# A change to a kernel

A Trainium2 kernel in Tile for eight cores. Each change is traced through the code before it is run; then its result is given, and at the end why.

## The inputs

From the reference program:

~~~python
kernel_name = 'mk_conv_attn_hybrid_d2_conv_nchw768_r2_1fb899'
~~~

The reference program's inputs, by name, type and shape, before any split over the cores:

~~~text
x: bfloat16 [8, 384, 32, 32]
L0_conv_conv_w: bfloat16 [384, 412]
L0_conv_conv_b: bfloat16 [384]
L1_attn_Wq: bfloat16 [384, 384]
L1_attn_Wk: bfloat16 [384, 384]
L1_attn_Wv: bfloat16 [384, 384]
L1_attn_Wo: bfloat16 [384, 384]
L1_attn_bo: bfloat16 [384]
L1_ffn_in_weight: bfloat16 [1536, 384]
L1_ffn_in_bias: bfloat16 [1536]
L1_ffn_out_weight: bfloat16 [1536, 384]
~~~

## The kernel

This version passes the check below. Parts that the changes do not touch are left out, as marked.

~~~python
from contextlib import ExitStack
from concourse import mybir
import concourse.bass as bass
from concourse.libnrt import (
    PhysicalAddress,
    get_dma_mask_from_physical,
    logical_to_physical_core_id,
)
BF = mybir.dt.bfloat16
F32 = mybir.dt.float32
ALU = mybir.AluOpType
AF = mybir.ActivationFunctionType
AX = mybir.AxisListType
ET = mybir.EngineType
N = 1024
C = 384
# ... lines 17 to 19 left out
QW = 256
SENDS = [(0, 512), (512, 256), (768, 256)]
def input_shard_spec():
    return {"x": (("core_a", "core_b", "hbm"), None, None, None)}
def _ap(view, offset, dims):
    return bass.AP(view.tensor, view.offset + offset, [list(view.ap[0])] + dims)
def kernel(tc, ins, outs):
# ... lines 27 to 30 left out
    V, S, G, PE, SP = nc.vector, nc.scalar, nc.gpsimd, nc.tensor, nc.sync
    with (
        tc.sbuf_pool(name="const", bufs=1) as cp,
        tc.sbuf_pool(name="acts", bufs=1) as ap_,
        tc.sbuf_pool(name="work", bufs=2) as wp,
        tc.sbuf_pool(name="pT", bufs=8) as pp,
        tc.psum_pool(name="ring", bufs=3) as rp,
        tc.psum_pool(name="acc", bufs=1) as accp,
        ExitStack() as es,
    ):
        def ring(dt=F32, name="ring"):
            return rp.tile([128, 2, 512 if dt == F32 else 1024], dt, name=name, tag="ring")
        def bank(tag, dt=F32):
            return accp.tile([128, 512 if dt == F32 else 1024], dt, name=tag, tag=tag)
        pro = ExitStack()
        scr = pro.enter_context(tc.sbuf_pool(name="scr", bufs=1))
        S.preload_act_table_set("natural_log_exp_and_others")
        xs = scr.tile([128, 3, N], BF, name="xs")
        SP.dma_start(out=xs[:, 0], in_=x[:, 0])
        S.dma_start(out=xs[:, 1], in_=x[:, 1])
        SP.dma_start(out=xs[:, 2], in_=x[:, 2])
        wc_nat = scr.tile([128, 3, C + 28], BF, name="wc_nat")
        SP.dma_start(out=wc_nat[:], in_=ins["L0_conv_conv_w"].rearrange("(m p) c -> p m c", p=128))
        w_nat = {}
        for nm in ("Wq", "Wk", "Wv"):
            w_nat[nm] = scr.tile([128, 3, C], BF, name=f"{nm}_nat")
            SP.dma_start(out=w_nat[nm][:], in_=ins[f"L1_attn_{nm}"].rearrange("(m p) c -> p m c", p=128))
        bias_nat = cp.tile([18, 128], BF, name="bias_nat")
        SP.dma_start(out=bias_nat[0:3], in_=ins["L0_conv_conv_b"].rearrange("(m p) -> m p", p=128))
        SP.dma_start(out=bias_nat[3:6], in_=ins["L1_attn_bo"].rearrange("(m p) -> m p", p=128))
        SP.dma_start(out=bias_nat[6:18], in_=ins["L1_ffn_in_bias"].rearrange("(m p) -> m p", p=128))
        idf = scr.tile([128, 128], F32, name="idf")
        G.memset(idf[:], 0.0)
        G.affine_select(out=idf[:], in_=idf[:], pattern=[[-1, 128]], compare_op=ALU.not_equal,
                        fill=1.0, base=0, channel_multiplier=1)
        ident = cp.tile([128, 128], BF, name="ident")
        G.tensor_copy(out=ident[:], in_=idf[:])
        gind = scr.tile([128, 3, 32], F32, name="gind")
        G.memset(gind[:], 1.0 / 12)
        for j in range(3):
            G.affine_select(out=gind[:, j], in_=gind[:, j], pattern=[[-12, 32]], compare_op=ALU.is_ge,
                            fill=0.0, base=128 * j, channel_multiplier=1)
            G.affine_select(out=gind[:, j], in_=gind[:, j], pattern=[[12, 32]], compare_op=ALU.is_ge,
                            fill=0.0, base=11 - 128 * j, channel_multiplier=-1)
        gindT = scr.tile([32, C], F32, name="gindT")
        G.memset(gindT[:], 1.0)
        G.affine_select(out=gindT[:], in_=gindT[:], pattern=[[1, C]], compare_op=ALU.is_ge,
                        fill=0.0, base=0, channel_multiplier=-12)
        G.affine_select(out=gindT[:], in_=gindT[:], pattern=[[-1, C]], compare_op=ALU.is_ge,
                        fill=0.0, base=11, channel_multiplier=12)
        mean_w = cp.tile([128, 128], BF, name="mean_w")
        G.memset(mean_w[:], 1.0 / C)
        ones_w = cp.tile([128, 128], BF, name="ones_w")
        G.memset(ones_w[:], 1.0)
        mask = cp.tile([128, 32], BF, name="mask")
        maskf = cp.tile([128, 32], F32, name="maskf")
        G.memset(maskf[:], 0.0)
        for q in range(4):
            G.affine_select(out=maskf[:], in_=maskf[:], pattern=[[-1, 32]], compare_op=ALU.not_equal,
                            fill=1.0, base=-32 * q, channel_multiplier=1)
        G.tensor_copy(out=mask[:], in_=maskf[:])
        fpad = scr.tile([128, 3, 38, 38], BF, name="fpad")
        G.memset(fpad[:, :, 0:3, :], 0.0)
        G.memset(fpad[:, :, 35:38, :], 0.0)
        G.memset(fpad[:, :, 3:35, 0:3], 0.0)
        G.memset(fpad[:, :, 3:35, 35:38], 0.0)
        invf = scr.tile([28, 104 + N + 104], BF, name="invf")
        G.memset(invf[:, 0:104], 0.0)
        G.memset(invf[:, 104 + N:], 0.0)
        def transpose_w_pe(src):
            pt = ring(BF, "ptw")
            for m in range(3):
                for j in range(3):
                    col = (j % 2) * C + m * 128
                    PE.transpose(pt[:, j // 2, col:col + 128], src[:, m, j * 128:(j + 1) * 128], ident[:])
            return pt
        def ptw_a(dst, pt, cpy):
            cpy(out=dst[:, 0:2, :], in_=pt[:, 0, 0:2 * C].rearrange("p (j c) -> p j c", j=2))
        def ptw_b(dst, pt, cpy):
            cpy(out=dst[:, 2, :], in_=pt[:, 1, 0:C])
        def row_sums(w, m, rs):
            junk = wp.tile([128, C], BF, name="junk", tag="junk")
            S.activation(out=junk[:], in_=w[:, m, :], func=AF.Copy, scale=-1.0 / C, accum_out=rs[:, m:m + 1])
        ms = es.enter_context(tc.manual_schedule(engines={ET.PE, ET.Activation, ET.DVE}))
        st = wp.tile([128, 3, 2, 6], F32, name="st")
        mv = wp.tile([128, 3, 2], F32, name="mv")
        for j in (0, 2):
            for hh in range(2):
                V.bn_stats(out=st[:, j, hh, :], in_=xs[:, j, hh * 512:(hh + 1) * 512])
            V.bn_aggr(out=mv[:, j, :], in_=st[:, j].rearrange("p a b -> p (a b)"))
        junkx = scr.tile([128, N], BF, name="junkx")
        junky = scr.tile([128, N], BF, name="junky")
        S.activation(out=junkx[:], in_=xs[:, 1], func=AF.Square, scale=1.0 / 32, accum_out=mv[:, 1, 1:2])
        S.activation(out=junky[:], in_=xs[:, 1], func=AF.Copy, scale=1.0 / 1024, accum_out=mv[:, 1, 0:1])
        sq = wp.tile([128, 2], F32, name="sq")
        m02 = mv[:, 0:3:2, :]
        V.tensor_mul(out=sq[:], in0=m02[:, :, 0], in1=m02[:, :, 0])
        V.tensor_add(out=m02[:, :, 1], in0=m02[:, :, 1], in1=sq[:])
        wcT = scr.tile([128, 3, C], BF, name="wcT")
        ptw = transpose_w_pe(wc_nat)
        pg = bank("fb")
        for j in (1, 0, 2):
            PE.matmul(pg[0:32, 0:2], lhsT=gind[:, j, :], rhs=mv[:, j, :], start=(j == 1), stop=(j == 2))
        rsum = {}
        for nm in ("Wq", "Wk", "Wv"):
# ... lines 136 to 159 stand in the diff
        wccT = scr.tile([28, C], BF, name="wccT")
        pb2 = bank("pvden", BF)
# ... lines 162 to 174 stand in the diff
        t8 = scr.tile([128, 8, 28, 8], BF, name="t8")
        t4 = scr.tile([128, 8, 28, 4], BF, name="t4")
        mk = mask[:]
        def gram(bb):
            pgm = ring(F32, "pgm")
            b0 = 2 * bb
            for b2 in range(2):
                for j in range(3):
                    for q in range(4):
                        r = 4 * (b0 + b2) + q
                        PE.matmul(pgm[32 * q:32 * q + 32, b2, 0:266], lhsT=fpad[:, j, 3 + r, 3:35],
# ... lines 186 to 198 stand in the diff
        gram(0)
        gram(1)
        pn = ring(F32, "pn")
        for hh in range(2):
            for j in range(3):
                PE.matmul(pn[0:28, hh, :], lhsT=ones_w[:, 0:28], rhs=f2[:, j, hh * 512:(hh + 1) * 512], start=(j == 0), stop=(j == 2))
# ... lines 205 to 215 stand in the diff
        iv = invf[0:1, :]
        for fam, (off, step) in enumerate(((-99, 33), (-96, 32), (-93, 31), (-3, 1))):
            SP.dma_start(out=invs[7 * fam:7 * fam + 7, :],
                         in_=bass.AP(iv.tensor, iv.offset + 104 + off, [list(iv.ap[0]), [step, 7], [1, N]]))
        wo_nat = cp.tile([128, 3, C], BF, name="Wo_nat")
        SP.dma_start(out=wo_nat[:], in_=ins["L1_attn_Wo"].rearrange("(m p) c -> p m c", p=128))
        win_nat = cp.tile([128, 12, C], BF, name="win_nat")
        SP.dma_start(out=win_nat[:], in_=ins["L1_ffn_in_weight"].rearrange("(m p) c -> p m c", p=128))
# ... lines 224 to 254 stand in the diff
                    PE.matmul(pc[0:28, (b % 4) * 128:(b % 4 + 1) * 128], lhsT=t4[:, b, :, q], rhs=ident[:],
# ... lines 256 to 265 stand in the diff
                S.activation(out=tsq[:, m, hs], in_=t[:, m, hs], func=AF.Square)
        def ln_stats(pm, p2, src, srcsq):
            for j in range(3):
                PE.matmul(pm, lhsT=mean_w[:], rhs=src(j), start=(j == 0), stop=(j == 2))
            for j in range(3):
                PE.matmul(p2, lhsT=mean_w[:], rhs=srcsq(j), start=(j == 0), stop=(j == 2))
        def ln_var(pm, p2, w, mu_sq):
            mu = wp.tile([128, w], F32, name="ln_mu", tag=f"ln_mu{w}")
            mu_sq(mu[:], pm)
            V.scalar_tensor_tensor(out=mu[:], in0=p2, scalar=1e-5, in1=mu[:], op0=ALU.add, op1=ALU.subtract)
            V.tensor_scalar_max(out=mu[:], in0=mu[:], scalar1=1e-5)
            return mu
        def ln_rstd(dst, mu):
            S.activation(out=mu[:], in_=mu[:], func=AF.Ln)
            S.activation(out=dst, in_=mu[:], func=AF.Exp, scale=-0.5)
        def sq_act(o, i):
# ... lines 282 to 288 stand in the diff
        vv = ap_.tile([128, 8, C], BF, name="vv")
        rT = wp.tile([128, 8], F32, name="rT")
        def proj_qk(dst, nm, m, hh, ps):
            hs = slice(hh * 512, (hh + 1) * 512)
            for j in range(3):
                PE.matmul(ps, lhsT=wT[nm][:, j, m * 128:(m + 1) * 128], rhs=t[:, j, hs], start=(j == 0), stop=(j == 2))
            V.tensor_mul(out=dst[:, m, hs], in0=ps, in1=rstd[:, hs])
# ... lines 296 to 302 stand in the diff
            V.tensor_copy(out=rT[:, 4 * hh:4 * hh + 4], in_=pr[:, 4 * hh:4 * hh + 4])
# ... lines 304 to 314 stand in the diff
        winT = cp.tile([128, 3, HID], BF, name="winT")
        WoT = cp.tile([128, 3, C], BF, name="WoT")
        def scores(c, g, kp):
            units = []
            for hp in range(2):
                units.append(ring(F32, "s"))
            for k2 in range(2):
                kb = 2 * kp + k2
                for h in range(4):
                    PE.matmul(units[h // 2][:, h % 2, k2 * QW:(k2 + 1) * QW],
                              lhsT=kT[32 * h:32 * h + 32, g, kb * 128:(kb + 1) * 128],
                              rhs=qT[32 * h:32 * h + 32, g, c * QW:(c + 1) * QW], start=True, stop=True,
                              tile_position=(32 * h, 0))
            return units
        def exps(units):
            pts = []
            for u in units:
                pt = pp.tile([128, 2, 2, QW], BF, name="pt", tag="pt")
                S.activation(out=pt[:].rearrange("p h k q -> p h (k q)"), in_=u[:], func=AF.Exp, scale=SCALE)
                pts.append(pt)
            return pts
        def pvden(acc, g, kp, pts):
            for k2 in range(2):
                kb = 2 * kp + k2
                for h in range(4):
                    PE.matmul(acc[32 * h:32 * h + 32, 0:QW], lhsT=vv[:, kb, (4 * g + h) * 32:(4 * g + h + 1) * 32],
                              rhs=pts[h // 2][:, h % 2, k2, :], start=(kb == 0), stop=False, tile_position=(0, 32 * h))
                for h in range(4):
                    PE.matmul(acc[32 * h:32 * h + 32, QW:2 * QW], lhsT=ones_w[:, 0:32],
                              rhs=pts[h // 2][:, h % 2, k2, :], start=False, stop=(kb == 7), tile_position=(0, 32 * h))
        def normalise(acc, c, g, last):
            if last:
                rec = wp.tile([128, QW], F32, name="rec", tag="rec")
                S.activation(out=rec[:], in_=acc[:, QW:2 * QW], func=AF.Ln)
                S.activation(out=rec[:], in_=rec[:], func=AF.Exp, scale=-1.0)
                V.tensor_mul(out=o_sb[:, g, c * QW:(c + 1) * QW], in0=acc[:, 0:QW], in1=rec[:])
# ... lines 351 to 358 stand in the diff
                proj_qk(dst, nm, g, hh, bank("fb"))
                yield
        def fill_transpose(dst, src):
            for half in range(2):
                pt = bank("fb", BF)
                js = (0, 1) if half == 0 else (2,)
                for j in js:
                    for m in range(3):
                        PE.transpose(pt[:, (j % 2) * C + m * 128:(j % 2) * C + (m + 1) * 128],
                                     src[:, m, j * 128:(j + 1) * 128], ident[:])
                V.tensor_copy(out=dst[:, js[0]:js[0] + len(js), :],
                              in_=pt[:, 0:len(js) * C].rearrange("p (j c) -> p j c", j=len(js)))
# ... lines 371 to 383 stand in the diff
            for i, (s0, w) in enumerate(SENDS):
                if s0 <= c * QW < s0 + w:
                    return i, slice(c * QW - s0, (c + 1) * QW - s0)
# ... lines 387 to 414 stand in the diff
                    k = 2 * k2 + i
                    for j in range(3):
                        PE.matmul(ph[:, i * QW:(i + 1) * QW], lhsT=winT[:, j, k * 128:(k + 1) * 128], rhs=n2[:, j, qs],
                                  start=(j == 0), stop=(j == 2))
                for i in range(2):
                    k = 2 * k2 + i
                    V.tensor_scalar(out=h_[:, k, cs], in0=ph[:, i * QW:(i + 1) * QW], scalar1=biasT[:, 6 + k:7 + k],
                                    scalar2=None, op0=ALU.add)
                yield
# ... lines 424 to 431 stand in the diff
                    PE.matmul(py[:, 0:w], lhsT=wout[:, k, m * 128:(m + 1) * 128], rhs=h_[:, k, :], start=(k == 0), stop=(k == 11))
                    if k % 3 == 2 and k < 11:
                        yield True
                V.tensor_add(out=yt[ci][:, m, :], in0=py[:, 0:w], in1=t2[:, m, s0:s0 + w])
                yield
        def phys(arm, r):
            return logical_to_physical_core_id(arm.logical - arm.logical % 8 + r, arm.node_id_4, trn_type="TRN2")
        def send(cc, ci):
            s0, w = SENDS[ci]
            for arm in tc.SwitchCoreId([ET.Pool], n=128):
                r = arm.logical % 8
                dst = phys(arm, 0)
                if r:
                    pa = PhysicalAddress.from_phys(dst)
                    cc.remote_dma(recv[ci][:, r - 1], yt[ci][:], remote_sem=cc.sems[ci], pid=pa.pnc,
                                  routing_id=pa.rid, dma_engine_mask=get_dma_mask_from_physical(phys(arm, r), dst))
                else:
                    tot = sum(bin(get_dma_mask_from_physical(phys(arm, q), dst)).count("1") for q in range(1, 8))
                    cc.wait_entry_barrier(synchronizes=[recv[0][:]])
                    cc.wait_inc(cc.sems[ci], tot, acquire=[recv[ci][:]])
            with tc.If(pid == 0):
                SP.dma_start(out=orr[:, 0, :, s0:s0 + w], in_=yt[ci][:])
                for j in range(3):
                    SP.dma_start(out=orr[:, 1:8, j, s0:s0 + w], in_=recv[ci][:, :, j])
        def pre_tail(c):
            qs = slice(c * QW, (c + 1) * QW)
            ci, cs = where(c)
# ... lines 459 to 469 stand in the diff
            ln_stats(pms[:, 0, 0:QW], pms[:, 1, 0:QW], lambda j: t2[:, j, qs], lambda j: tq[:, j, :])
            mu = ln_var(pms[:, 0, 0:QW], pms[:, 1, 0:QW], QW, sq_act)
            r2 = wp.tile([128, QW], BF, name="r2", tag="r2")
            ln_rstd(r2[:], mu)
            for j in range(3):
# ... lines 475 to 539 stand in the diff
                c, g, kp = steps[i - 1]
                if i < len(steps):
# ... lines 542 to 548 stand in the diff
                if kp == 0:
                    acc = bank("pvden")
                pvden(acc, g, kp, prev)
# ... lines 552 to 562 stand in the diff
            def banks1(m):
                if m == 0:
                    pb_[0] = bank("pvden")
# ... lines 566 to 572 stand in the diff
~~~

## The check

Each version is built for the chip and then run in the instruction-level simulator with its race detector on. The run must end, and the outputs must be finite and agree with the reference within bounds. A version can fail by a data race, a semaphore race, a deadlock, NaN or inf, wrong values, a read of memory that it has not written, or a refusal by the build. The simulator fills memory that was never written with NaN and refuses most reads of bytes that still belong to an earlier tile. Tile gives a tile its slot at its first write; tiles of one tag take their slots in the order in which the code first writes them, while other ready work may be reordered; a deadlock over slots is found when the kernel is built.

## Change 1, to the kernel above

~~~diff
--- before.py
+++ after.py
@@ -136,24 +136,29 @@
             rsum[nm] = cp.tile([128, 3], F32, name=f"rs{nm}")
         def center_w(nm):
             for m in range(3):
-                row_sums(w_nat[nm], m, rsum[nm])
                 G.tensor_scalar(out=w_nat[nm][:, m, :], in0=w_nat[nm][:, m, :], scalar1=rsum[nm][:, m:m + 1], scalar2=1.0,
                                 op0=ALU.add, op1=ALU.mult)
         gs = wp.tile([32, 4], F32, name="gs")
         V.tensor_copy(out=gs[:, 0:2], in_=pg[0:32, 0:2])
         V.tensor_mul(out=gs[:, 2:3], in0=gs[:, 0:1], in1=gs[:, 0:1])
         V.scalar_tensor_tensor(out=gs[:, 2:3], in0=gs[:, 1:2], scalar=1e-5, in1=gs[:, 2:3], op0=ALU.add, op1=ALU.subtract)
-        ptw_a(wcT, ptw, S.copy)
+        ptw_b(wcT, ptw, V.tensor_copy)
+        for m in range(3):
+            row_sums(w_nat["Wq"], m, rsum["Wq"])
         S.activation(out=gs[:, 3:4], in_=gs[:, 2:3], func=AF.Ln)
         ab = wp.tile([32, 2], F32, name="ab")
         S.activation(out=ab[:, 0:1], in_=gs[:, 3:4], func=AF.Exp, scale=-0.5)
         V.scalar_tensor_tensor(out=ab[:, 1:2], in0=gs[:, 0:1], scalar=-1.0, in1=ab[:, 0:1], op0=ALU.mult, op1=ALU.mult)
+        for m in range(3):
+            row_sums(w_nat["Wk"], m, rsum["Wk"])
+        ptw_a(wcT, ptw, V.tensor_copy)
+        center_w("Wq")
+        center_w("Wk")
         pg2 = bank("pvden")
         for j in range(3):
             PE.matmul(pg2[:, 2 * j:2 * j + 2], lhsT=gindT[:, j * 128:(j + 1) * 128], rhs=ab[:], start=True, stop=True)
         abc = wp.tile([128, 3, 2], F32, name="abc")
         V.tensor_copy(out=abc[:], in_=pg2[:, 0:6].rearrange("p (j t) -> p j t", t=2))
-        ptw_b(wcT, ptw, S.copy)
         biasT = cp.tile([128, 18], F32, name="biasT")
         pb = bank("fb", BF)
         PE.transpose(pb[:, 0:18], bias_nat[:], ident[0:18, 0:18])
@@ -162,13 +167,20 @@
         for m in range(3):
             PE.transpose(pb2[0:28, m * 128:(m + 1) * 128], wc_nat[:, m, C:C + 28], ident[:])
         S.copy(out=biasT[:], in_=pb[:, 0:18])
+        S.copy(out=wccT[:], in_=pb2[0:28, 0:C])
         f2 = scr.tile([128, 3, N], BF, name="f2")
         fin = fpad[:, :, 3:35, 3:35]
         for j in range(3):
             V.tensor_scalar(out=fin[:, j], in0=xs[:, j].rearrange("p (r c) -> p r c", c=32), scalar1=abc[:, j, 0:1],
                             scalar2=abc[:, j, 1:2], op0=ALU.mult, op1=ALU.add)
-        for j in range(3):
+        for j in range(2):
             S.activation(out=f2[:, j], in_=xs[:, j], func=AF.Square, scale=abc[:, j, 0:1], bias=abc[:, j, 1:2])
+        for m in range(3):
+            junkv = wp.tile([128, C], BF, name="junkv", tag="junkv")
+            V.tensor_scalar(out=junkv[:], in0=w_nat["Wv"][:, m, :], scalar1=-1.0 / C, scalar2=None, op0=ALU.mult, op1=ALU.add,
+                            accum_out=rsum["Wv"][:, m:m + 1])
+        center_w("Wv")
+        V.tensor_mul(out=f2[:, 2].rearrange("p (r c) -> p r c", c=32), in0=fin[:, 2], in1=fin[:, 2])
         gsb = scr.tile([128, 8, 266], BF, name="gsb")
         dg = scr.tile([128, 8, 28, 32], BF, name="dg")
         t16 = scr.tile([128, 8, 28, 16], BF, name="t16")
@@ -186,13 +198,15 @@
                                   rhs=fpad[:, j, r:r + 7, :].rearrange("p a b -> p (a b)"),
                                   start=(j == 0), stop=(j == 2), tile_position=(0, 32 * q))
             S.copy(out=gsb[:, b0:b0 + 2, :], in_=pgm[:, :, 0:266])
-        def diag(E, bb):
+        def pick(E, bb):
             b0 = 2 * bb
             gv = gsb[:, b0:b0 + 2]
             for fam, (off, step) in enumerate(((0, 39), (3, 38), (6, 37), (3 * 38, 1))):
                 E.tensor_mul(out=dg[:, b0:b0 + 2, fam * 7:(fam + 1) * 7, :],
                              in0=_ap(gv, off, [[266, 2], [step, 7], [1, 32]]),
                              in1=_ap(mk, 0, [[0, 2], [0, 7], [1, 32]]))
+        def tree(E, bb):
+            b0 = 2 * bb
             E.tensor_add(out=t16[:, b0:b0 + 2], in0=dg[:, b0:b0 + 2, :, 0:16], in1=dg[:, b0:b0 + 2, :, 16:32])
             E.tensor_add(out=t8[:, b0:b0 + 2], in0=t16[:, b0:b0 + 2, :, 0:8], in1=t16[:, b0:b0 + 2, :, 8:16])
             E.tensor_add(out=t4[:, b0:b0 + 2], in0=t8[:, b0:b0 + 2, :, 0:4], in1=t8[:, b0:b0 + 2, :, 4:8])
@@ -205,11 +219,14 @@
         gram(2)
         gram(3)
         lnt = scr.tile([28, N], F32, name="lnt")
-        diag(V, 0)
+        pick(G, 3)
+        pick(V, 0)
+        tree(V, 0)
         V.tensor_scalar_max(out=lnt[:], in0=pn[0:28].rearrange("p a b -> p (a b)"), scalar1=1e-24)
-        diag(G, 3)
-        diag(V, 1)
-        S.copy(out=wccT[:], in_=pb2[0:28, 0:C])
+        pick(V, 1)
+        tree(V, 1)
+        pick(V, 2)
+        tree(V, 2)
         S.activation(out=lnt[:], in_=lnt[:], func=AF.Ln)
         S.activation(out=invf[:, 104:104 + N], in_=lnt[:], func=AF.Exp, scale=-0.5)
         invs = scr.tile([28, N], BF, name="invs")
@@ -224,31 +241,45 @@
         wout = cp.tile([128, 12, C], BF, name="wout")
         SP.dma_start(out=wout[:], in_=ins["L1_ffn_out_weight"].rearrange("(m p) c -> p m c", p=128))
         t = ap_.tile([128, 3, N], BF, name="t")
-        pcv = [ring(F32, "pcv") for m in range(3)]
         wT = {}
-        for m in range(3):
-            nm = ("Wq", "Wk", "Wv")[m]
-            for hh in range(2):
-                for j in range(3):
-                    PE.matmul(pcv[m][:, hh, :], lhsT=wcT[:, j, m * 128:(m + 1) * 128],
-                              rhs=fpad[:, j, 3 + 16 * hh:19 + 16 * hh, 3:35], start=(j == 0), stop=False)
-                if m == 2:
-                    PE.matmul(pcv[m][:, hh, :], lhsT=ident[:], rhs=xs[:, m, hh * 512:(hh + 1) * 512], start=False, stop=False)
+        def qkv_weight(nm):
             wT[nm] = cp.tile([128, 3, C], BF, name=f"{nm}T")
-            center_w(nm)
-            for tag, js in (("pvden", (0, 1)), ("fb", (2,))):
-                ptq = bank(tag, BF)
+            for js in ((0, 1), (2,)):
+                ptq = bank("pvden", BF)
                 for j in js:
                     for m2 in range(3):
                         col = (j % 2) * C + m2 * 128
                         PE.transpose(ptq[:, col:col + 128], w_nat[nm][:, m2, j * 128:(j + 1) * 128], ident[:])
                 S.copy(out=wT[nm][:, js[0]:js[0] + len(js), :], in_=ptq[:, 0:len(js) * C].rearrange("p (j c) -> p j c", j=len(js)))
-        diag(V, 2)
+        pcA, pcB, pcC = ring(F32, "pcA"), ring(F32, "pcB"), ring(F32, "pcC")
+        pcD = bank("fb")
+        pcv = {(0, 0): pcA[:, 0, :], (1, 0): pcA[:, 1, :], (0, 1): pcB[:, 0, :], (1, 1): pcB[:, 1, :],
+               (2, 0): pcC[:, 0, :], (2, 1): pcD[:]}
+        def conv_f(m, hh):
+            for j in range(3):
+                PE.matmul(pcv[m, hh], lhsT=wcT[:, j, m * 128:(m + 1) * 128],
+                          rhs=fpad[:, j, 3 + 16 * hh:19 + 16 * hh, 3:35], start=(j == 0), stop=False)
+            if m == 2:
+                PE.matmul(pcv[m, hh], lhsT=ident[:], rhs=xs[:, m, hh * 512:(hh + 1) * 512], start=False, stop=False)
+        qkv_weight("Wq")
+        conv_f(0, 0)
+        conv_f(1, 0)
+        qkv_weight("Wk")
+        conv_f(2, 0)
+        conv_f(0, 1)
+        qkv_weight("Wv")
+        conv_f(1, 1)
+        conv_f(2, 1)
         V.tensor_mul(out=invs[:], in0=invs[:], in1=invf[:, 104:104 + N])
+        tree(V, 3)
+        rsw = cp.tile([128, 12], F32, name="rsw")
+        for m in range(12):
+            row_sums(win_nat, m, rsw)
+            G.tensor_scalar(out=win_nat[:, m, :], in0=win_nat[:, m, :], scalar1=rsw[:, m:m + 1], scalar2=1.0, op0=ALU.add, op1=ALU.mult)
         corrT = scr.tile([28, N], BF, name="corrT")
         tsq = scr.tile([128, 3, N], BF, name="tsq")
         for hh in range(2):
-            pc = bank(("pvden", "fb")[hh])
+            pc = bank("pvden")
             hs = slice(hh * 512, (hh + 1) * 512)
             for b in range(4 * hh, 4 * hh + 4):
                 for q in range(4):
@@ -256,10 +287,10 @@
                               start=(q == 0), stop=(q == 3))
             V.tensor_mul(out=corrT[:, hs], in0=pc[0:28, :], in1=invs[:, hs])
             for m in (2, 0, 1):
-                PE.matmul(pcv[m][:, hh, :], lhsT=wccT[:, m * 128:(m + 1) * 128], rhs=corrT[:, hs], start=False, stop=True)
-            S.activation(out=t[:, 2, hs], in_=pcv[2][:, hh, :], func=AF.Identity, bias=biasT[:, 2:3])
+                PE.matmul(pcv[m, hh], lhsT=wccT[:, m * 128:(m + 1) * 128], rhs=corrT[:, hs], start=False, stop=True)
+            S.activation(out=t[:, 2, hs], in_=pcv[2, hh], func=AF.Identity, bias=biasT[:, 2:3])
             for m in (0, 1):
-                V.scalar_tensor_tensor(out=t[:, m, hs], in0=pcv[m][:, hh, :], scalar=biasT[:, m:m + 1],
+                V.scalar_tensor_tensor(out=t[:, m, hs], in0=pcv[m, hh], scalar=biasT[:, m:m + 1],
                                        in1=xs[:, m, hs], op0=ALU.add, op1=ALU.add)
             V.tensor_mul(out=tsq[:, 2, hs], in0=t[:, 2, hs], in1=t[:, 2, hs])
             for m in (0, 1):
@@ -282,7 +313,7 @@
             S.activation(out=o, in_=i, func=AF.Square)
         def sq_dve(o, i):
             V.tensor_copy(out=o, in_=i)
-            V.tensor_mul(out=o, in0=o, in1=o)
+            G.tensor_mul(out=o, in0=o, in1=o)
         rstd = ap_.tile([128, N], BF, name="rstd")
         qT = ap_.tile([128, 3, N], BF, name="qT")
         kT = ap_.tile([128, 3, N], BF, name="kT")
@@ -296,7 +327,10 @@
         def proj_v(b, ps):
             for j in range(3):
                 PE.matmul(ps[:, 0:C], lhsT=t[:, j, b * 128:(b + 1) * 128], rhs=wT["Wv"][:, j, :], start=(j == 0), stop=(j == 2))
-            V.tensor_scalar(out=vv[:, b, :], in0=ps[:, 0:C], scalar1=rT[:, b:b + 1], scalar2=None, op0=ALU.mult)
+            if b % 2:
+                S.activation(out=vv[:, b, :], in_=ps[:, 0:C], func=AF.Copy, scale=rT[:, b:b + 1])
+            else:
+                V.tensor_scalar(out=vv[:, b, :], in0=ps[:, 0:C], scalar1=rT[:, b:b + 1], scalar2=None, op0=ALU.mult)
         def rstd_cols(hh, pr):
             for b in range(4 * hh, 4 * hh + 4):
                 PE.matmul(pr[:, b:b + 1], lhsT=rstd[0:1, b * 128:(b + 1) * 128], rhs=ones_w[0:1, 0:1], start=True, stop=True)
@@ -304,11 +338,16 @@
         h0, h1 = slice(0, 512), slice(512, 1024)
         pms = ring(F32, "pms")
         ln_stats(pms[:, 0, :], pms[:, 1, :], lambda j: t[:, j, h0], lambda j: tsq[:, j, h0])
+        pm_, p2_ = bank("pvden"), bank("fb")
+        ps = ring(F32, "pqk")
+        for nm, o in (("Wk", ps[:, 0, :]), ("Wq", ps[:, 1, :])):
+            for j in range(3):
+                PE.matmul(o, lhsT=wT[nm][:, j, 0:128], rhs=t[:, j, h0], start=(j == 0), stop=(j == 2))
         mu0 = ln_var(pms[:, 0, :], pms[:, 1, :], 512, sq_act)
+        ln_stats(pm_[:], p2_[:], lambda j: t[:, j, h1], lambda j: tsq[:, j, h1])
         ln_rstd(rstd[:, h0], mu0)
-        ps = ring(F32, "pqk")
-        proj_qk(kT, "Wk", 0, 0, ps[:, 0, :])
-        proj_qk(qT, "Wq", 0, 0, ps[:, 1, :])
+        V.tensor_mul(out=kT[:, 0, h0], in0=ps[:, 0, :], in1=rstd[:, h0])
+        V.tensor_mul(out=qT[:, 0, h0], in0=ps[:, 1, :], in1=rstd[:, h0])
         o_sb = ap_.tile([128, 3, N], BF, name="o_sb")
         t2 = ap_.tile([128, 3, N], BF, name="t2")
         n2 = ap_.tile([128, 3, N], BF, name="n2")
@@ -351,8 +390,11 @@
                 return
             pd = wp.tile([128, 2 * QW], F32, name="pd", tag="pd")
             V.tensor_copy(out=pd[:], in_=acc[:])
-            V.reciprocal(out=pd[:, QW:2 * QW], in_=pd[:, QW:2 * QW])
-            G.tensor_mul(out=o_sb[:, g, c * QW:(c + 1) * QW], in0=pd[:, 0:QW], in1=pd[:, QW:2 * QW])
+            def part(k):
+                d = pd[:, QW + k * 128:QW + (k + 1) * 128]
+                V.reciprocal(out=d, in_=d)
+                G.tensor_mul(out=o_sb[:, g, c * QW + k * 128:c * QW + (k + 1) * 128], in0=pd[:, k * 128:(k + 1) * 128], in1=d)
+            later.extend([lambda: part(0), lambda: part(1)])
         def fill_proj():
             for dst, nm, g, hh in ((kT, "Wk", 1, 0), (qT, "Wq", 1, 0), (kT, "Wk", 1, 1), (kT, "Wk", 2, 0), (qT, "Wq", 2, 0),
                                    (kT, "Wk", 2, 1), (qT, "Wq", 0, 1), (qT, "Wq", 1, 1), (qT, "Wq", 2, 1)):
@@ -371,13 +413,7 @@
                 yield
         def fill_weights():
             yield from fill_transpose(WoT, wo_nat)
-            for g4 in range(4):
-                for m in range(3 * g4, 3 * g4 + 3):
-                    junk = wp.tile([128, C], BF, name="junk", tag="junk")
-                    rs = wp.tile([128, 1], F32, name="rs", tag="rs")
-                    V.tensor_scalar(out=junk[:], in0=win_nat[:, m, :], scalar1=-1.0 / C, scalar2=None, op0=ALU.mult, op1=ALU.add, accum_out=rs[:])
-                    G.tensor_scalar(out=win_nat[:, m, :], in0=win_nat[:, m, :], scalar1=rs[:], scalar2=1.0, op0=ALU.add, op1=ALU.mult)
-                yield
+        def fill_win():
             for g4 in range(4):
                 yield from fill_transpose(winT[:, :, g4 * C:(g4 + 1) * C], win_nat[:, 3 * g4:3 * g4 + 3, :])
         def where(c):
@@ -387,28 +423,38 @@
         def fill_pre(c):
             qs = slice(c * QW, (c + 1) * QW)
             ci, cs = where(c)
-            po = None
-            for m in range(3):
-                if m != 1:
-                    po = bank("fb")
-                o = po[:, (m % 2) * QW:(m % 2 + 1) * QW]
-                for j in range(3):
-                    PE.matmul(o, lhsT=WoT[:, j, m * 128:(m + 1) * 128], rhs=o_sb[:, j, qs], start=(j == 0), stop=(j == 2))
-                V.scalar_tensor_tensor(out=t2[:, m, qs], in0=o, scalar=biasT[:, 3 + m:4 + m], in1=t[:, m, qs],
-                                       op0=ALU.add, op1=ALU.add)
-                if m:
-                    yield
+            while "Wo" not in done or (c and f"pre{c - 1}" not in done):
+                yield "blocked"
+            for ms in ((0, 1), (2,)):
+                po = bank("fb")
+                for m in ms:
+                    o = po[:, (m % 2) * QW:(m % 2 + 1) * QW]
+                    for j in range(3):
+                        PE.matmul(o, lhsT=WoT[:, j, m * 128:(m + 1) * 128], rhs=o_sb[:, j, qs], start=(j == 0), stop=(j == 2))
+                for m in ms:
+                    V.scalar_tensor_tensor(out=t2[:, m, qs], in0=po[:, (m % 2) * QW:(m % 2 + 1) * QW], scalar=biasT[:, 3 + m:4 + m],
+                                           in1=t[:, m, qs], op0=ALU.add, op1=ALU.add)
+                yield
             tq = wp.tile([128, 3, QW], BF, name="tq", tag="tq")
             V.tensor_mul(out=tq[:], in0=t2[:, :, qs], in1=t2[:, :, qs])
+            yield
             pms = bank("fb")
             ln_stats(pms[:, 0:QW], pms[:, QW:2 * QW], lambda j: t2[:, j, qs], lambda j: tq[:, j, :])
-            mu = ln_var(pms[:, 0:QW], pms[:, QW:2 * QW], QW, sq_dve)
+            mu = wp.tile([128, QW], F32, name="mu", tag="mu2")
+            V.tensor_copy(out=mu[:], in_=pms[:, 0:QW])
+            V.tensor_mul(out=mu[:], in0=mu[:], in1=mu[:])
+            V.scalar_tensor_tensor(out=mu[:], in0=pms[:, QW:2 * QW], scalar=1e-5, in1=mu[:], op0=ALU.add, op1=ALU.subtract)
+            V.tensor_scalar_max(out=mu[:], in0=mu[:], scalar1=1e-5)
+            yield
             yield
             r2 = wp.tile([128, QW], BF, name="r2", tag="r2")
             ln_rstd(r2[:], mu)
             V.tensor_mul(out=n2[:, :, qs], in0=t2[:, :, qs], in1=_ap(r2[:], 0, [[0, 3], [1, QW]]))
             yield
+            yield
             h_ = hid[ci]
+            while "win" not in done:
+                yield "blocked"
             for k2 in range(6):
                 ph = bank("fb")
                 for i in range(2):
@@ -424,8 +470,10 @@
         def fill_out(ci):
             s0, w = SENDS[ci]
             h_ = hid[ci]
-            S.activation(out=h_[:], in_=h_[:], func=AF.Gelu)
-            yield
+            while not {"pre0", "pre1"} <= done:
+                yield "blocked"
+            for k in (0, 4, 8):
+                S.activation(out=h_[:, k:k + 4], in_=h_[:, k:k + 4], func=AF.Gelu)
             for m in range(3):
                 py = bank("fb")
                 for k in range(12):
@@ -459,11 +507,12 @@
             po = ring(F32, "po")
             po2 = ring(F32, "po2")
             tq = wp.tile([128, 3, QW], BF, name="tq", tag="tq")
+            oo = [(po[:, 0], po[:, 1], po2[:, 0])[m][:, 0:QW] for m in range(3)]
             for m in range(3):
-                o = (po[:, 0], po[:, 1], po2[:, 0])[m][:, 0:QW]
                 for j in range(3):
-                    PE.matmul(o, lhsT=WoT[:, j, m * 128:(m + 1) * 128], rhs=o_sb[:, j, qs], start=(j == 0), stop=(j == 2))
-                V.scalar_tensor_tensor(out=t2[:, m, qs], in0=o, scalar=biasT[:, 3 + m:4 + m], in1=t[:, m, qs],
+                    PE.matmul(oo[m], lhsT=WoT[:, j, m * 128:(m + 1) * 128], rhs=o_sb[:, j, qs], start=(j == 0), stop=(j == 2))
+            for m in range(3):
+                V.scalar_tensor_tensor(out=t2[:, m, qs], in0=oo[m], scalar=biasT[:, 3 + m:4 + m], in1=t[:, m, qs],
                                        op0=ALU.add, op1=ALU.add)
                 S.activation(out=tq[:, m, :], in_=t2[:, m, qs], func=AF.Square)
             pms = ring(F32, "pmt")
@@ -475,65 +524,76 @@
                 V.tensor_mul(out=n2[:, j, qs], in0=t2[:, j, qs], in1=r2[:])
             S.activation(out=hid[1][:], in_=hid[1][:], func=AF.Gelu)
             h_ = hid[ci]
-            for k2 in range(6):
-                ph = ring(F32, "ph") if k2 % 2 == 0 else ph
-                for i in range(2):
-                    k = 2 * k2 + i
-                    o = ph[:, k2 % 2, i * QW:(i + 1) * QW]
+            for k4 in range(3):
+                ph = ring(F32, "ph")
+                for i in range(4):
+                    k = 4 * k4 + i
+                    o = ph[:, i // 2, (i % 2) * QW:(i % 2 + 1) * QW]
                     for j in range(3):
                         PE.matmul(o, lhsT=winT[:, j, k * 128:(k + 1) * 128], rhs=n2[:, j, qs], start=(j == 0), stop=(j == 2))
-                    S.activation(out=h_[:, k, cs], in_=o, func=AF.Gelu, bias=biasT[:, 6 + k:7 + k])
-        def out_tail(ci, banks):
+                for i in range(4):
+                    k = 4 * k4 + i
+                    S.activation(out=h_[:, k, cs], in_=ph[:, i // 2, (i % 2) * QW:(i % 2 + 1) * QW], func=AF.Gelu, bias=biasT[:, 6 + k:7 + k])
+        def out_tail(ci, banks, share):
             s0, w = SENDS[ci]
+            ys = []
             for m in range(3):
                 py = banks(m)
+                ys.append(py)
                 for k in range(12):
                     PE.matmul(py[:, 0:w], lhsT=wout[:, k, m * 128:(m + 1) * 128], rhs=hid[ci][:, k, :], start=(k == 0), stop=(k == 11))
-                V.tensor_add(out=yt[ci][:, m, :], in0=py[:, 0:w], in1=t2[:, m, s0:s0 + w])
+                if m != 0 or not share:
+                    for m2 in ((0, 1) if m == 1 and share else (m,)):
+                        V.tensor_add(out=yt[ci][:, m2, :], in0=ys[m2][:, 0:w], in1=t2[:, m2, s0:s0 + w])
         steps = [(c, g, kp) for c in range(4) for g in range(3) for kp in range(4)]
         units = scores(*steps[0])
         pts = exps(units)
-        pm_, p2_ = bank("pvden"), bank("fb")
-        ln_stats(pm_[:], p2_[:], lambda j: t[:, j, h1], lambda j: tsq[:, j, h1])
         mu1 = ln_var(pm_[:], p2_[:], 512, sq_act)
         ln_rstd(rstd[:, h1], mu1)
         units = scores(*steps[1])
-        proj_qk(kT, "Wk", 0, 1, bank("fb"))
-        pr = bank("pvden")
+        pr = bank("fb")
         rstd_cols(0, pr)
+        proj_qk(kT, "Wk", 0, 1, bank("pvden"))
+        for b in range(4):
+            proj_v(b, bank(("fb", "pvden")[b % 2]))
+        pr = bank("fb")
         rstd_cols(1, pr)
-        for b in range(8):
-            proj_v(b, bank(("fb", "pvden")[b % 2]))
+        for b in range(4, 8):
+            proj_v(b, bank(("pvden", "fb")[b % 2]))
         pro.close()
         late = es.enter_context(tc.sbuf_pool(name="late", bufs=1))
         recv = [late.tile([128, 7, 3, w], BF, name=f"recv{i}") for i, (_, w) in enumerate(SENDS)]
         yt = [late.tile([128, 3, w], BF, name=f"y{i}") for i, (_, w) in enumerate(SENDS)]
         orr = out.rearrange("b (j p) h w -> p b j (h w)", p=128)
         hid = [late.tile([128, 12, w], BF, name=f"hid{i}") for i, (_, w) in enumerate(SENDS)]
-        fillers = [(0, fill_proj()), (0, fill_weights())]
+        fillers = [(0, fill_proj(), "proj"), (9, fill_weights(), "Wo")]
+        later = []
         holder = []
+        done = set()
         with tc.collective(replica_groups=[list(range(8))], shared_outs=[r[:] for r in recv], sems=len(SENDS)) as cc:
             def run_filler(i, n):
                 while n > 0:
-                    ready = [f for f in fillers if f[0] <= i]
-                    if holder and holder[0] in ready:
-                        ready.remove(holder[0])
-                        ready.insert(0, holder[0])
-                    if not ready:
+                    progressed = False
+                    for f in list(holder) or [f for f in fillers if f[0] <= i]:
+                        r = next(f[1], "end")
+                        if r == "blocked":
+                            continue
+                        progressed = True
+                        if r == "end":
+                            fillers.remove(f)
+                            holder.clear()
+                            done.add(f[2])
+                            if f[2] == "out0":
+                                send(cc, 0)
+                        else:
+                            n -= 1
+                            holder[:] = [f] if r else []
+                            if not r:
+                                fillers.remove(f)
+                                fillers.append(f)
+                        break
+                    if not progressed:
                         return
-                    f = ready[0]
-                    try:
-                        held = next(f[1])
-                        n -= 1
-                        holder[:] = [f] if held else []
-                        if len(ready) > 1 and not held:
-                            fillers.remove(f)
-                            fillers.append(f)
-                    except StopIteration:
-                        holder.clear()
-                        fillers.remove(f)
-                        if f[2:] == ("out0",):
-                            send(cc, 0)
             prev = pts
             acc = None
             for i in range(1, len(steps) + 1):
@@ -542,7 +602,7 @@
                     pts = exps(units)
                 if i + 1 < len(steps):
                     units = scores(*steps[i + 1])
-                n = 2 if i < 12 else (1 if i < 24 else 1.5)
+                n = 1 if i < 12 else 1.5
                 k = int(n * (i + 1)) - int(n * i)
                 if k == 2:
                     run_filler(i, 1)
@@ -552,11 +612,17 @@
                 if kp == 3:
                     normalise(acc, c, g, i == len(steps))
                     if g == 2 and c < 3:
-                        fillers.append((i + 3, fill_pre(c)))
+                        fillers.append((i + 3, fill_pre(c), f"pre{c}"))
+                        if c == 0:
+                            fillers.append((i, fill_win(), "win"))
                         if c == 1:
-                            fillers.append((i + 12, fill_out(0), "out0"))
+                            fillers.append((i, fill_out(0), "out0"))
                 prev = pts
                 run_filler(i, 1)
+                if kp != 3 and later:
+                    later.pop(0)()
+            while later:
+                later.pop(0)()
             run_filler(1000, 1000)
             pre_tail(3)
             pb_ = {}
@@ -566,7 +632,7 @@
                 if m == 2:
                     pb_[2] = bank("fb")
                 return (pb_[0][:, 0:QW], pb_[0][:, QW:], pb_[2] if m == 2 else None)[m]
-            out_tail(1, banks1)
+            out_tail(1, banks1, True)
             send(cc, 1)
-            out_tail(2, lambda m: ring(F32, "py")[:, 0, :])
+            out_tail(2, lambda m: ring(F32, "py")[:, 0, :], False)
             send(cc, 2)
~~~

### Trace

1. Hunks in order.
- Prologue: Wq/Wk row sums move ahead, `ptw_a`/`ptw_b` go to V, `wccT` is copied earlier, Wv sums go to V through `junkv`, and `f2[:, 2]` is squared on V.
- `diag` splits into `pick` and `tree`.
- Conv: `pcv` becomes a dict over pcA, pcB, pcC and pcD (`fb`). `qkv_weight` uses only `pvden`. `rsw` and the win centring come early.
- Correction: both halves use `pvden`.
- `sq_dve` uses G. `proj_v` alternates S and V. The h1 statistics move earlier.
- `normalise` defers its parts through `later`.
- Fillers: `fill_win`, "blocked" yields, names in `done`, new tag `mu2`, new `run_filler`.
- Tail: `oo`, four-wide `ph`, shared adds in `out_tail`, new bank order for `pr` and `proj_v`.

2. Space. New bytes: `junkv` 2×768, `mu2` 2×1024, `rsw` 64, less `rs` 2×32. With 32-byte padding per partition:
- const: four of 256, mask 64, maskf 128, three rsum 192, biasT 96, rsw 64, weights 39168; sum 40736.
- acts: 45056. pT: 8×2048 = 16384.
- work, one buffer: small tiles 352, junk and junkv 1536, ln_mu512 2048, ln_mu256 1024, mu2 1024, rec 1024, pd 2048, tq 1536, r2 512; sum 11104, doubled 22208.
- scr: xs 6144, wc_nat 2496, w_nat 6912, idf/gind/gindT 2432, fpad 8672, invf 2464, junkx/junky 4096, wcT 2304, wccT 768, f2 6144, gsb 4256, dg 14336, t16/t8/t4 12544, lnt 4096, invs 2048, corrT 2048, tsq 6144; sum 87904.
Total is 212288. The Trainium skill's SBUF page gives 224 KiB less 16 KiB scratch, about 208 KiB (about 212,800 bytes), so about 500 bytes remain. `late` needs 43008 + 6144 + 24576 = 73728, under scr. It fits narrowly, provided nothing unseen takes more.

3. Are the prologue sums made before use? `row_sums(w_nat["Wq"], ...)` and the Wk one precede `center_w`. For Wv, the V `tensor_scalar` with `accum_out=rsum["Wv"]` precedes `center_w("Wv")`. It sums w·(-1/C), the same quantity. V waits on S only for `ab`, and S's Ln waits on V's `gs`, which is earlier in V's order. No cycle forms.

4. Does `f2[:, 2]` keep its value? `fin[:, 2]` is the affine result and the product is its square, rounded once more in bf16. `fin` is written just before by V. Only rounding changes.

5. `pick(G, 3)` follows `gram(3)`, and `tree(V, 3)` precedes the first `t4` matmul for b=6. Trees 0, 1 and 2 cover b=0..5, so all of `t4` is written.

6. PSUM: three ring slots of two banks plus `pvden` and `fb` make eight banks. The ring order is ptw, pgm0, pgm1, pn, pgm2, pgm3, pcA, pcC, pcB. pn's reader `V.tensor_scalar_max` and the gsb copies all come before the conv. `fb` held `pb`, freed by the biasT copy; pcD then holds it until `t[:, 2, h1]`. Does anything else take `fb` meanwhile? `qkv_weight` and `pc` both use `pvden`, so no. Each of the six `pcv` entries is a whole bank of its own, so `start=True` on one does not clear another's written-bits.

7. Does PE hang inside `qkv_weight`? Its second `ptq` waits for S's copy, which sits behind Ln/Exp of `lnt`, which waits for V after trees already fed by gsb copies earlier on S. None of it needs a later PE instruction. In the correction, half 1's `pc` waits for V's corrT product of half 0, already issued.

8. h1 statistics: `pm_` takes `pvden` after corrT, `p2_` takes `fb` after pcD. Both are read by `ln_var` after `exps(units)` and neither tag is claimed between. pms, pqk, s, s: the second s needs pms, whose readers are earlier in V and S order. Step 1's scores need kT columns 256..511, inside h0.

9. `pr` for columns 0..3 goes to `fb`, kT to `pvden`, then b=0..3 on fb, pvden, fb, pvden. The second `pr` on `fb` follows b=2's reader. b=4..7 go pvden, fb, pvden, fb. rT columns 0..3 are written before b=1 or 3 reads them, 4..7 before b=5. An ACTIVATE may take a `[128,1]` scale operand, as the ScalarE page of the Trainium skill says, and PSUM input is legal for it.

10. Does one filler per step feed scores in time? Unit u of `fill_proj` runs at i=u for the first eight. Scores for step 4 are issued at i=3 and need units 1 and 2. Step 6 at i=5 needs unit 3. Step 8 at i=7 needs 4 and 5. Step 10 at i=9 needs unit 6. Step 24 at i=23 needs unit 7. At i=9 rotation gives Wo first, so qT(2,1) is written at i=10, far before its use at i=31 for step 32.

11. Are deferred parts written before `fill_pre` reads `o_sb`? c=0, g=2 ends at i=12. `later.pop(0)()` runs at i=13 (kp=0) and i=14 (kp=1), and `fill_pre(0)` starts at 15. For c=1 it is 24, then 25 and 26, start 27. For c=2 it is 36, 37, 38, start no earlier than 39. `part` binds its own call's `pd`; the next `pd` is four steps on, with two buffers. The last step takes the `last` branch.

12. Can `run_filler` stop with work left? `fill_win` and `fill_weights` never block. pre0 needs Wo and win, pre1 needs pre0, pre2 needs pre1, out0 needs pre0 and pre1. The chain is acyclic. "blocked" leaves the list alone; "end" adds the name. A holder is only `fill_out` in mid-accumulation, past its blocking loop. Every other filler's `fb` reads come before its yield, including `pms` through `mu`. `run_filler(1000, 1000)` drains the rest and `send(cc, 0)` is met once, before sends 1 and 2.

13. `fill_pre` banks: m=0,1 use the two halves sequentially, each group stopped before the next start. A start clears bits, not data, so the first half stands. The same holds for four-wide `ph` and for `banks1` shared by m=0 and m=1, with both adds after m=1. `out_tail(2, ..., False)` adds per m from separate ring tiles.

14. G's operands `rsw`, `win_nat` and `pd` are all in SBUF. win centring precedes `fill_win`; `row_sums(win_nat, m, rsw)` reads before G's in-place write.

15. Weighing: no fault was followed to a failure. The riskiest new access is PE's read of `o_sb` in `fill_pre` after deferred writes, closed by `fillers.append((i + 3, fill_pre(c), f"pre{c}"))` against pops at i+1 and i+2. The remaining doubt is the space margin of about 500 bytes. The forecast is a pass.

Verdict before the run: it passes the check (chance of passing: 83 in 100).

### Result

The version passed the check.

## Why change 1 passed

A near version read memory that it had not written, or went out of bounds:

~~~text
concourse.bass_interp.WorkerFailure: Worker process crashed during simulation: 1 (exit code 1), 2 (exit code 1), 3 (exit code 1), 4 (exit code 1), 5 (exit code 1), 6 (exit code 1), 7 (exit code 1), 8 (exit code 1)
Worker 1 raised RuntimeError: Attempt to read data for sbuf tensor qT_597 (id: 76) accessed memory that's uninitialized
(The other workers' errors are in this exception's `raised`, and on stderr.)
~~~

From that version to this one (the hunks that bear on the fault; 4 others are left out):

~~~diff
--- before.py
+++ after.py
@@ -561,29 +567,32 @@
         orr = out.rearrange("b (j p) h w -> p b j (h w)", p=128)
         hid = [late.tile([128, 12, w], BF, name=f"hid{i}") for i, (_, w) in enumerate(SENDS)]
-        fillers = [(0, fill_proj()), (0, fill_weights())]
+        fillers = [(0, fill_proj(), "proj"), (9, fill_weights(), "Wo")]
         later = []
         holder = []
+        done = set()
         with tc.collective(replica_groups=[list(range(8))], shared_outs=[r[:] for r in recv], sems=len(SENDS)) as cc:
             def run_filler(i, n):
                 while n > 0:
-                    ready = [f for f in fillers if f[0] <= i]
-                    if holder and holder[0] in ready:
-                        ready.remove(holder[0])
-                        ready.insert(0, holder[0])
-                    if not ready:
+                    progressed = False
+                    for f in list(holder) or [f for f in fillers if f[0] <= i]:
+                        r = next(f[1], "end")
+                        if r == "blocked":
+                            continue
+                        progressed = True
+                        if r == "end":
+                            fillers.remove(f)
+                            holder.clear()
+                            done.add(f[2])
+                            if f[2] == "out0":
+                                send(cc, 0)
+                        else:
+                            n -= 1
+                            holder[:] = [f] if r else []
+                            if not r:
+                                fillers.remove(f)
+                                fillers.append(f)
+                        break
+                    if not progressed:
                         return
-                    f = ready[0]
-                    try:
-                        held = next(f[1])
-                        n -= 1
-                        holder[:] = [f] if held else []
-                        if len(ready) > 1 and not held:
-                            fillers.remove(f)
-                            fillers.append(f)
-                    except StopIteration:
-                        holder.clear()
-                        fillers.remove(f)
-                        if f[2:] == ("out0",):
-                            send(cc, 0)
             prev = pts
             acc = None
~~~

The risk is `scores(*steps[i + 1])` outrunning `fill_proj`. The rate fell to `n = 1 if i < 12 else 1.5`, so below i=12 each trip runs one filler unit, after that trip's scores.

Step 4, the first with g=1, is scored at i=3. It reads `kT` and `qT` of group 1, which are units 1 and 2. `(9, fill_weights(), "Wo")` keeps the weights filler out until i=9, so those units run at i=1 and i=2.

The near version, whose rate no printed hunk changes, has `(0, fill_weights())`, with rotation. There i=1 writes `kT` group 1, i=2 goes to the weights, and the `qT` unit comes only at the end of i=3, after the scores. The message names `qT`. That step's `rhs=qT[...]` in `scores` is the only printed read of `qT`, and the half of `kT` group 1 that it needs was already written.

The kernel before the change also had both fillers at 0, but `n = 2 if i < 12` gave two units a trip, so `fill_proj` still advanced once per trip.

The rule comes from the code, with the message confirming it: the read must follow its write in the order the code issues them. The "blocked" gates order other fillers and do not protect `qT`.

On a chip. No chip run of this version is shown, and a pass in the simulator leaves that open.

The trace in hindsight. The forecast was right. Step 10 decided it, and its schedule recounts: units 1 to 8 at i=1 to 8, Wo at i=9, `qT(2,1)` at i=10, needed at i=31. It closed the very risk that the near version shows, although step 15 ranked the `o_sb` read as riskiest. One number in step 2 is false: each `rsum` tile is `[128, 3]` in F32, 12 bytes padded to 32, so the three take 96 bytes and not 192. The const sum is then 40640 and the total 212192 against about 212,800, a margin of about 600 bytes and not about 500; the conclusion that it fits is unchanged, and the pass agrees with it. That sum rested on no unseen tile adding bytes, as step 2 said. The pass also agrees with the bank and filler orders of steps 6 to 9 and 12.

To carry over. When a change lowers how often interleaved generators run or alters their start trips, list the trip at which each unit is issued and compare it with the trip that first reads its output, counting the share that rotation gives to other generators.
